# A change to a kernel

A Trainium2 kernel in raw Bass. Each change is traced through the code before it is run; then its result is given, and at the end why.

## The inputs

From the reference program:

~~~python
kernel_name = 'mk_prb_d1_jaxref_r8_8b841f'
~~~

The reference program's inputs, by name, type and shape:

~~~text
L0_attn_x: float32 [4, 1024, 128]
L0_attn_W_in: float32 [128, 128]
L0_attn_Kx: float32 [64, 1, 3]
L0_attn_Kz: float32 [64, 1, 3]
L0_attn_W_xproj: float32 [24, 64]
L0_attn_W_dt: float32 [64, 8]
L0_attn_b_dt: float32 [64]
L0_attn_A_log: float32 [64, 8]
L0_attn_D: float32 [64]
L0_attn_W_out: float32 [128, 128]
L0_ffn_w12: float32 [8, 512, 128]
L0_ffn_w3: float32 [8, 128, 256]
L0_ffn_gate_w: float32 [8, 128]
~~~

## The kernel

This version passes the check below. Parts that the changes do not touch are left out, as marked.

~~~python
from contextlib import ExitStack
import concourse.bass as bass
from concourse import mybir
ALU = mybir.AluOpType
ACT = mybir.ActivationFunctionType
AX_X = mybir.AxisListType.X
F32 = mybir.dt.float32
F32R = mybir.dt.float32r
P = 128
GROUP = 512
TILES = GROUP // P
LN_EPS = 1e-5
CLIP_MIN = 1e-4
# ... lines 14 to 21 stand in the diff
        self.sem, self.per, self.base = sem, per, base
    def at(self, window, done):
        return window * self.per + (self.base + done)
def mixer_moe_kernel(nc, x, w_in_t, conv_taps, wx_bc_t, wx_dt, w_dt_t, b_dt, a_log, d_skip, w_out_y, w_out_yz,
                     w12_t, w3_t, gate_t, select, ident, rank_key, out):
    BATCHES, L, D = x.shape
    GROUPS = L // GROUP
    EXPERTS, H2 = w12_t.shape[1:]
    HB = H2 // 2 // P
    UNITS = EXPERTS
    HALVES = HB
    INNER = w_out_yz.shape[0] // 2
    NJ = a_log.shape[1]
# ... lines 35 to 37 left out
    x_v = x.rearrange("b (g t p) d -> b g p t d", g=GROUPS, p=P)
    out_v = out.rearrange("b (g t p) d -> b g p t d", g=GROUPS, p=P)
    with ExitStack() as ctx:
        def sb(name, shape, dt=F32):
            return ctx.enter_context(nc.sbuf_tensor(name, shape, dt))
        def stage(name, per, base=0):
            return Stage(ctx.enter_context(nc.semaphore(name)), per, base)
        def event(name):
            return ctx.enter_context(nc.semaphore(name))
        w12_f = sb("w12_f", [P, EXPERTS, H2])
        w12_hi = sb("w12_hi", [P, EXPERTS, H2], F32R)
        w12_lo = sb("w12_lo", [P, EXPERTS, H2], F32R)
        w3_sb = sb("w3_sb", [P, EXPERTS, HB, D])
# ... lines 51 to 60 left out
        taps = sb("taps", [P, 3])
# ... lines 62 to 73 left out
        wy_in = sb("wy_in", [P, D])
        wy_neg = sb("wy_neg", [P, D])
        wyz_in = sb("wyz_in", [P, D])
# ... lines 77 to 96 stand in the diff
        score = sb("score", [P, TILES, EXPERTS])
        score2 = sb("score2", [P, TILES, EXPERTS])
# ... lines 99 to 102 left out
        one_hot = [sb(f"one_hot{n}", [P, TILES, EXPERTS]) for n in range(2)]
        margin = sb("margin", [P, TILES])
        lean = sb("lean", [P, TILES])
# ... lines 106 to 111 stand in the diff
        conv = sb("conv", [P, GROUP])
        xz = sb("xz", [P, GROUP])
        xx = sb("xx", [P, GROUP])
        bc = sb("bc", [P, GROUP])
        bc_r = sb("bc_r", [P, GROUP], F32R)
        pre = sb("pre", [INNER, GROUP])
        pre_exp = sb("pre_exp", [INNER, GROUP])
        delta = sb("delta", [P, GROUP])
        decay = [sb(f"decay{j}", [P, GROUP]) for j in range(NJ)]
        bx = [sb(f"bx{j}", [P, GROUP]) for j in range(NJ)]
        state = [[sb(f"state{s}{j}", [P, GROUP]) for j in range(NJ)] for s in range(2)]
        mix = sb("mix", [P, TILES, D])
        h_ps = [ctx.enter_context(nc.psum_tensor(f"h_ps{a}", [P, 2, GROUP], F32)) for a in range(2)]
        y_ps = [ctx.enter_context(nc.psum_tensor(f"y_ps{s}", [P, TILES, D], F32)) for s in range(2)]
        s_ps = [ctx.enter_context(nc.psum_tensor(f"s_ps{s}", [P, GROUP], F32)) for s in range(2)]
# ... lines 127 to 135 stand in the diff
        w12_hi_done = event("w12_hi_done")
        w12_lo_done = event("w12_lo_done")
# ... lines 138 to 143 left out
        bn_done = stage("bn_done", TILES, 2 * TILES)
        rstd_step = stage("rstd_step", RSTD_STEPS, 2 * RSTD_STEPS)
        xn_done = stage("xn_done", TILES, 2 * TILES)
        xt_full = stage("xt_full", 1, 2)
        xt_hi_done = stage("xt_hi_done", 1, 2)
        xt_lo_done = stage("xt_lo_done", 1, 2)
# ... lines 150 to 155 stand in the diff
        silu_done = stage("silu_done", UNITS * HALVES)
        hid_done = stage("hid_done", UNITS * HALVES, 2)
# ... lines 158 to 163 stand in the diff
        proj_full = stage("proj_full", 1)
        bc_tanh_done = stage("bc_tanh_done", 1)
# ... lines 166 to 172 stand in the diff
        bx_done = stage("bx_done", NJ)
        drive_done = stage("drive_done", NJ)
        scan_done = stage("scan_done", NJ)
        c_state_done = stage("c_state_done", NJ)
        state_sum_step = stage("state_sum_step", NJ - 1)
# ... lines 178 to 184 stand in the diff
            return s_ps[(g * len(USES) + USES.index(use)) % 2]
        def first_bank(use):
            return s_ps[FIRST_USES.index(use) % 2]
        def flat(t):
            return t[:, :, :].rearrange("p t d -> p (t d)")
        comb_ps = flat(y_ps[1])
        SMALL = ((id_sb, ident), (win_f, w_in_t), (gate_f, gate_t), (key_sb, rank_key))
        LATE = ((sel_f, select), (taps, conv_taps), (wx_dt_sb, wx_dt), (w_dt_sb, w_dt_t), (b_dt_sb, b_dt),
# ... lines 193 to 223 stand in the diff
                pool.sem_inc(st.sem, st.base)
            for s in range(2):
                pool.sem_inc(out_stored[s], 16)
            pool.sem_inc(xt_moved[0], 32)
            nc.gpsimd.memset(wp[:, :], 0.0).then_inc(consts_set, 1)
            nc.gpsimd.memset(power[:, :], -0.5).then_inc(consts_set, 1)
            nc.gpsimd.memset(quarter[:, :], 0.25).then_inc(consts_set, 1)
            nc.gpsimd.memset(h_in[0][:, 0:1], 0.0).then_inc(consts_set, 1)
            nc.gpsimd.memset(h_in[1][:, GROUP + 1:GROUP + 2], 0.0).then_inc(consts_set, 1)
            pool.wait_ge(consts_set, 5)
            def inverse_deviation(w):
                even, odd = bn[:, :, 0:3], bn[:, :, 3:6]
                pool.wait_ge(bn_done.sem, bn_done.at(w, TILES))
                nc.gpsimd.tensor_tensor(mean_sum[:, :], even[:, :, 1], odd[:, :, 1], ALU.add)
                nc.gpsimd.tensor_tensor(mean_gap[:, :], even[:, :, 1], odd[:, :, 1], ALU.subtract)
# ... lines 239 to 245 stand in the diff
                pool.wait_ge(rstd_step.sem, rstd_step.at(w, 3))
# ... lines 247 to 252 stand in the diff
                for g in range(GROUPS):
# ... lines 254 to 278 stand in the diff
        @block.scalar
        def _(act):
# ... lines 281 to 286 stand in the diff
                if halo:
                    nc.scalar.copy(h_in[0][:, GROUP + 1:GROUP + 2], ps[:, 0:1])
# ... lines 289 to 302 stand in the diff
            act.wait_ge(late_loaded, 16 * len(LATE))
            nc.scalar.copy(sel_r[INNER:P, :, :], sel_f[INNER:P, :, :]).then_inc(sel_done, 1)
# ... lines 305 to 313 left out
            nc.scalar.activation(a_ln[:, :], a_exp[:, :], ACT.Ln, bias=1.0).then_inc(a_act_step, 1)
            nc.scalar.preload_act_table_set("silu_and_others")
            for e in range(1, EXPERTS):
# ... lines 317 to 326 stand in the diff
                    def conv_silu():
                        act.wait_ge(conv_stepped.sem, conv_stepped.at(w, 3))
                        nc.scalar.activation(xz[:, :], conv[:, :], ACT.Silu).then_inc(xz_done.sem, 1)
                        nc.scalar.activation(xx[0:INNER, :], conv[0:INNER, :], ACT.Silu).then_inc(xz_done.sem, 1)
                        nc.scalar.activation(xx[INNER:P, :], conv[0:INNER, :], ACT.Silu).then_inc(xz_done.sem, 1)
# ... lines 332 to 388 stand in the diff
                                                          in1=score[:, :, :], op0=ALU.mult, op1=ALU.add)
                elif n == MARGIN_STEP:
                    last = nc.vector.tensor_tensor(margin[:, :], top[0][:, :], top[1][:, :], ALU.subtract)
                elif n == 13:
                    nc.vector.tensor_tensor(both[:, :, :], one_hot[0][:, :, :], one_hot[1][:, :, :], ALU.add)
                    last = nc.vector.tensor_tensor(apart[:, :, :], one_hot[0][:, :, :], one_hot[1][:, :, :], ALU.subtract)
                elif n == 14:
                    dve.wait_ge(lean_done.sem, lean_done.at(w, 1))
                    last = nc.vector.scalar_tensor_tensor(out=leaned[:, :, :], in0=apart[:, :, :], scalar=0.5,
                                                          in1=wide(lean), op0=ALU.mult, op1=ALU.mult)
# ... lines 399 to 426 stand in the diff
                                           op0=ALU.mult, op1=ALU.max).then_inc(a_dve_step, 1)
            nc.vector.tensor_scalar(wy_neg[:, :], wy_in[:, :], -1.0, None, ALU.mult).then_inc(w_out_done, 1)
            nc.vector.tensor_scalar(wxz[0:INNER, :], wyz_in[0:INNER, :], d_sb[:, 0:1], None, ALU.mult).then_inc(w_out_done, 1)
            nc.vector.tensor_copy(wxz[INNER:P, :], wyz_in[INNER:P, :]).then_inc(w_out_done, 1)
            dve.wait_ge(a_act_step, 2)
            nc.vector.scalar_tensor_tensor(out=a_sum[:, :], in0=a_in[:, :], scalar=0.0, in1=a_ln[:, :],
                                           op0=ALU.max, op1=ALU.add).then_inc(a_dve_step, 1)
            dve.wait_ge(a_dve_step, 2)
            nc.vector.tensor_scalar(a_neg[:, :], a_sum[:, :], A_MIN, -1.0, ALU.add, ALU.mult).then_inc(a_dve_step, 1)
            for e in range(1, EXPERTS):
# ... lines 437 to 449 stand in the diff
                        nc.vector.tensor_tensor(hid[u % 2][a][:, :], h_ps[a][:, 1, :], g_sb[a][:, :], ALU.mult).then_inc(hid_done.sem, 1)
                    def gate(u):
                        dve.wait_ge(y_full.sem, y_full.at(w, u + 1))
                        dve.wait_ge(acc_done.sem, acc_done.at(w, u - 1 if u > 1 else u - 2))
                        if u == 0:
                            dve.wait_ge(gate_stepped.sem, gate_stepped.at(w - 2, GATE_STEPS))
# ... lines 456 to 463 stand in the diff
                                                           in1=conv[:, :], op0=ALU.mult, op1=ALU.add).then_inc(conv_stepped.sem, 1)
                    def keep_pre():
                        dve.wait_ge(proj_full.sem, proj_full.at(w, 1))
# ... lines 467 to 474 stand in the diff
                    def b_times_x(j):
                        dve.wait_ge(bc_full.sem, bc_full.at(w, j + 1))
                        if j == 0:
# ... lines 478 to 488 stand in the diff
                        nc.vector.scalar_tensor_tensor(out=bx[j][:, :], in0=decay[j][:, :], scalar=1.0, in1=bx[j][:, :],
                                                       op0=ALU.subtract, op1=ALU.mult).then_inc(drive_done.sem, 1)
                    def scan(j):
                        dve.wait_ge(drive_done.sem, drive_done.at(w, j + 1))
                        first = 0.0 if g == 0 else state[0][j][:, GROUP - 1:GROUP]
                        nc.vector.tensor_tensor_scan(state[g][j][:, :], decay[j][:, :], bx[j][:, :], first, ALU.mult, ALU.add).then_inc(scan_done.sem, 1)
                    def c_times_state(j):
# ... lines 496 to 553 stand in the diff
                pe.wait_ge(xn_done.sem, xn_done.at(w, TILES))
                for t in range(TILES):
                    last = nc.tensor.transpose(ps[:, t * P:(t + 1) * P], xn[:, t, :], id_sb[:, :])
# ... lines 557 to 561 left out
            def scores(w, hi, lo, ps):
                pe.wait_ge(xt_lo_done.sem, xt_lo_done.at(w, 1))
                for t in range(TILES):
                    c = slice(t * P, (t + 1) * P)
                    last = three_pass(ps[:, t * EXPERTS:(t + 1) * EXPERTS], hi[:, c], lo[:, c],
                                      gate_hi[:, :], gate_lo[:, :])
                last.then_inc(score_full.sem, 1)
            def project_in(w, hi, lo, ps):
                three_pass(ps[:, :], win_hi[:, :], win_lo[:, :], hi[:, :], lo[:, :]).then_inc(h_in_full.sem, 1)
            pe.wait_ge(small_loaded, 16 * len(SMALL))
            transpose_xn(-2, first_bank("xt-2"))
# ... lines 573 to 579 stand in the diff
            project_in(-1, new_hi, new_lo, first_bank("h_in-1"))
            pe.wait_ge(late_loaded, 16 * len(LATE))
# ... lines 582 to 588 stand in the diff
                for g in range(GROUPS):
                    w = i * GROUPS + g
                    def hidden(u, a):
                        if g == 0 and a == 0:
                            pe.wait_ge(w12_lo_done, u + 1)
                        if u == 0 and a == 0:
                            pe.wait_ge(xt_moved[g], 32 * i + 32)
                        pe.wait_ge(hid_done.sem, hid_done.at(w, HALVES * u + a - 1))
                        for part in range(2):
                            c = slice((part * HALVES + a) * P, (part * HALVES + a + 1) * P)
# ... lines 599 to 606 stand in the diff
                            for a in range(HALVES):
                                last = nc.tensor.matmul(y_ps[u % 2][:, t, :], hid[u % 2][a][:, t * P:(t + 1) * P], w3_sb[:, u, a, :],
                                                        start=(a == 0), stop=(a == HALVES - 1))
                        last.then_inc(y_full.sem, 1)
                    def project():
                        pe.wait_ge(xz_done.sem, xz_done.at(w, 1))
                        nc.tensor.matmul(bank(g, "proj")[:, :], wp[:, :], xz[0:INNER, :], start=True, stop=True).then_inc(proj_full.sem, 1)
                    def spread(n):
                        if n == 0:
                            pe.wait_ge(bc_split.sem, bc_split.at(w, 2))
# ... lines 617 to 626 stand in the diff
                            pe.wait_ge(c_state_done.sem, c_state_done.at(w, n - NJ - 1))
                        nc.tensor.matmul(bank(g, f"bc{n}")[:, :], sel_r[INNER:P, n, :], bc_r[INNER:P, :], start=True, stop=True).then_inc(bc_full.sem, 1)
                    def project_out():
                        pe.wait_ge(state_sum_step.sem, state_sum_step.at(w, 3))
                        for t in range(TILES):
                            c = slice(t * P, (t + 1) * P)
                            nc.tensor.matmul(bank(g, "mix")[:, c], bx[0][:, c], wy_neg[:, :], start=True, stop=False)
# ... lines 634 to 666 stand in the diff
def kernel(**inputs):
# ... lines 668 to 678 left out
    experts, d, hidden = w3.shape
    nj = dstate * inner // P
    a_log = arr("L0_attn_A_log").T.reshape(nj, P).T
    taps = np.concatenate([arr("L0_attn_Kx")[:, 0, :], arr("L0_attn_Kz")[:, 0, :]], axis=0)
# ... lines 683 to 715 left out
~~~

## The check

Each version is built for the chip and then run in the instruction-level simulator with its race detector on. The run must end, and the outputs must be finite and agree with the reference within bounds. A version can fail by a data race, a semaphore race, a deadlock, NaN or inf, wrong values, a read of memory that it has not written, or a refusal by the build. The simulator fills memory that was never written with NaN and refuses most reads of bytes that still belong to an earlier tile.

## Change 1, to the kernel above

~~~diff
--- before.py
+++ after.py
@@ -14,8 +14,8 @@
 A_MIN = 1e-4
 PRE_MAX = 20.0
 LOWEST = -3.0e38
-GATE_STEPS = 16
-RSTD_STEPS = 5
+GATE_STEPS = 15
+RSTD_STEPS = 6
 MARGIN_STEP = 8
 class Stage:
     def __init__(self, sem, per, base=0):
@@ -77,20 +77,21 @@
         wxz = sb("wxz", [P, D])
         power = sb("power", [P, TILES])
         quarter = sb("quarter", [P, TILES])
-        x_sb = [sb(f"x_sb{s}", [P, TILES, D]) for s in range(2)]
+        WINDOWS = BATCHES * GROUPS
+        x_sb = sb("x_sb", [P, WINDOWS, TILES, D])
         xt_hi = [sb(f"xt_hi{s}", [P, GROUP], F32R) for s in range(2)]
         xt_lo = [sb(f"xt_lo{s}", [P, GROUP], F32R) for s in range(2)]
         new_hi = sb("new_hi", [P, GROUP], F32R)
         new_lo = sb("new_lo", [P, GROUP], F32R)
         gates = [sb(f"gates{s}", [P, TILES, EXPERTS]) for s in range(2)]
         h_in = [sb(f"h_in{s}", [P, GROUP + 2]) for s in range(2)]
-        acc = [sb(f"acc{s}", [P, TILES, D]) for s in range(2)]
         bn = sb("bn", [P, TILES, 6])
         mean_sum = sb("mean_sum", [P, TILES])
         mean_gap = sb("mean_gap", [P, TILES])
         gap_sq = sb("gap_sq", [P, TILES])
         square_sum = sb("square_sum", [P, TILES])
-        mean = sb("mean", [P, TILES])
+        neg_mean = sb("neg_mean", [P, TILES])
+        shift = sb("shift", [P, TILES])
         var_eps = sb("var_eps", [P, TILES])
         rstd = sb("rstd", [P, TILES])
         xn = sb("xn", [P, TILES, D])
@@ -106,6 +107,7 @@
         both = sb("both", [P, TILES, EXPERTS])
         apart = sb("apart", [P, TILES, EXPERTS])
         leaned = sb("leaned", [P, TILES, EXPERTS])
+        acc = [sb(f"acc{s}", [P, TILES, D]) for s in range(2)]
         g_sb = [sb(f"g_sb{a}", [P, GROUP]) for a in range(2)]
         hid = [[sb(f"hid{s}{a}", [P, GROUP]) for a in range(HALVES)] for s in range(2)]
         gated = [sb(f"gated{s}", [P, TILES, D]) for s in range(2)]
@@ -127,9 +129,9 @@
         small_loaded = event("small_loaded")
         late_loaded = event("late_loaded")
         w12_loaded = [event(f"w12_loaded{e}") for e in range(EXPERTS)]
-        w3_loaded = event("w3_loaded")
+        w3_loaded = [event(f"w3_loaded{e}") for e in range(EXPERTS)]
         xt_moved = [event(f"xt_moved{s}") for s in range(2)]
-        x_loaded = [event(f"x_loaded{s}") for s in range(2)]
+        x_loaded = [event(f"x_loaded{s}") for s in range(3)]
         consts_set = event("consts_set")
         win_hi_done = event("win_hi_done")
         win_lo_done = event("win_lo_done")
@@ -150,6 +152,7 @@
         score_full = stage("score_full", 1, 2)
         h_in_full = stage("h_in_full", 1, 2)
         h_in_done = stage("h_in_done", 1, 2)
+        score_kept = stage("score_kept", 1, 2)
         gate_stepped = stage("gate_stepped", GATE_STEPS, 2 * GATE_STEPS)
         lean_done = stage("lean_done", 1, 2)
         h_full = stage("h_full", UNITS * HALVES, 2)
@@ -158,6 +161,7 @@
         y_full = stage("y_full", UNITS, 2)
         gated_done = stage("gated_done", UNITS, 2)
         acc_done = stage("acc_done", UNITS + 1, 2)
+        acc_loaded = [event(f"acc_loaded{s}") for s in range(2)]
         out_stored = [event(f"out_stored{s}") for s in range(2)]
         conv_stepped = stage("conv_stepped", 3)
         xz_done = stage("xz_done", 3)
@@ -166,7 +170,7 @@
         pre_done = stage("pre_done", 1)
         bc_split = stage("bc_split", 2)
         bc_full = stage("bc_full", 2 * NJ)
-        softplus_step = stage("softplus_step", 3)
+        softplus_step = stage("softplus_step", 2)
         delta_done = stage("delta_done", 1)
         decay_done = stage("decay_done", NJ)
         clip_done = stage("clip_done", NJ)
@@ -178,7 +182,7 @@
         mix_full = stage("mix_full", 1)
         mix_done = stage("mix_done", 1, 1)
         block = ctx.enter_context(nc.Block())
-        USES = (["proj"] + [f"bc{n}" for n in range(NJ)] + ["xt", "score", "h_in"]
+        USES = (["proj", "bc0", "bc1", "xt", "bc2", "bc3", "score", "h_in"]
                 + [f"bc{n}" for n in range(NJ, 2 * NJ)] + ["mix"])
         FIRST_USES = ["xt-2", "score-2", "h_in-2", "xt-1", "score-1", "h_in-1"]
         def bank(g, use):
@@ -193,31 +197,38 @@
                 (a_in, a_log), (d_sb, d_skip), (wy_in, w_out_y), (wyz_in, w_out_yz), (wx_bc_sb, wx_bc_t))
         @block.sync
         def _(sp):
-            sp.dma_start(x_sb[0][:, :, :], x_v[0, 0]).then_inc(x_loaded[0], 16)
+            def load_expert(e):
+                sp.dma_start(w12_f[:, e, :], w12_t[:, e, :]).then_inc(w12_loaded[e], 16)
+                sp.dma_start(w3_sb[:, e, :, :], w3_t[:, e, :, :]).then_inc(w3_loaded[e], 16)
+            sp.dma_start(x_sb[:, 0, :, :], x_v[0, 0]).then_inc(x_loaded[0], 16)
             for dst, src in SMALL:
                 sp.dma_start(dst[:], src).then_inc(small_loaded, 16)
-            sp.dma_start(w12_f[:, 0, :], w12_t[:, 0, :]).then_inc(w12_loaded[0], 16)
+            sp.dma_start(x_sb[:, 1, :, :], x_v[0, 1]).then_inc(x_loaded[1], 16)
+            load_expert(0)
             for dst, src in LATE:
                 sp.dma_start(dst[:], src).then_inc(late_loaded, 16)
-            sp.dma_start(x_sb[1][:, :, :], x_v[0, 1]).then_inc(x_loaded[1], 16)
-            for e in range(1, EXPERTS):
-                sp.dma_start(w12_f[:, e, :], w12_t[:, e, :]).then_inc(w12_loaded[e], 16)
-            sp.dma_start(w3_sb[:, :, :, :], w3_t).then_inc(w3_loaded, 16)
+            load_expert(1)
+            for n in range(GROUPS, WINDOWS):
+                sp.dma_start(x_sb[:, n, :, :], x_v[n // GROUPS, n % GROUPS]).then_inc(x_loaded[2], 16)
+            for e in range(2, EXPERTS):
+                load_expert(e)
             with sp.Fori(0, BATCHES) as i:
                 for g in range(GROUPS):
                     w = i * GROUPS + g
+                    sp.wait_ge(x_loaded[2], 16 * (WINDOWS - GROUPS))
+                    sp.wait_ge(x_loaded[g], 16)
+                    sp.wait_ge(out_stored[g], 16 * i + 16)
+                    sp.dma_start(acc[g][:, :, :], x_sb[:, w, :, :]).then_inc(acc_loaded[g], 16)
                     sp.wait_ge(xt_lo_done.sem, xt_lo_done.at(w - 1, 1))
                     sp.wait_ge(h_full.sem, h_full.at(w, 0))
                     sp.dma_start(xt_hi[1 - g][:, :].bitcast(F32), new_hi[:, :].bitcast(F32)).then_inc(xt_moved[1 - g], 16)
                     sp.dma_start(xt_lo[1 - g][:, :].bitcast(F32), new_lo[:, :].bitcast(F32)).then_inc(xt_moved[1 - g], 16)
-                    sp.wait_ge(acc_done.sem, acc_done.at(w, 1))
-                    sp.dma_start(x_sb[g][:, :, :], x_v[(i + 1) % BATCHES, g]).then_inc(x_loaded[g], 16)
                     sp.wait_ge(acc_done.sem, acc_done.at(w, UNITS + 1))
                     sp.dma_start(out_v[i, g], acc[g][:, :, :]).then_inc(out_stored[g], 16)
             for g in range(GROUPS):
                 sp.wait_ge(out_stored[g], 16 * (BATCHES + 1))
-                sp.wait_ge(x_loaded[g], 16 * (BATCHES + 1))
             sp.wait_ge(xt_moved[0], 32 * (BATCHES + 1))
+            sp.wait_ge(xt_moved[1], 32 * BATCHES)
         @block.gpsimd
         def _(pool):
             for st in (h_full, hid_done, y_full, gated_done, acc_done, mix_done):
@@ -239,7 +250,7 @@
                 nc.gpsimd.tensor_tensor(square_sum[:, :], even[:, :, 2], odd[:, :, 2], ALU.add).then_inc(rstd_step.sem, 1)
                 pool.wait_ge(rstd_step.sem, rstd_step.at(w, 1))
                 nc.gpsimd.tensor_tensor(gap_sq[:, :], mean_gap[:, :], mean_gap[:, :], ALU.mult)
-                nc.gpsimd.tensor_scalar(mean[:, :], mean_sum[:, :], 0.5, 0.0, ALU.mult, ALU.add)
+                nc.gpsimd.tensor_scalar(neg_mean[:, :], mean_sum[:, :], -0.5, 0.0, ALU.mult, ALU.add)
                 nc.gpsimd.tensor_scalar(square_sum[:, :], square_sum[:, :], 1.0 / D, LN_EPS, ALU.mult, ALU.add).then_inc(rstd_step.sem, 1)
                 pool.wait_ge(rstd_step.sem, rstd_step.at(w, 2))
                 nc.gpsimd.tensor_tensor(gap_sq[:, :], gap_sq[:, :], quarter[:, :], ALU.mult).then_inc(rstd_step.sem, 1)
@@ -247,6 +258,8 @@
                 nc.gpsimd.tensor_tensor(var_eps[:, :], square_sum[:, :], gap_sq[:, :], ALU.add).then_inc(rstd_step.sem, 1)
                 pool.wait_ge(rstd_step.sem, rstd_step.at(w, 4))
                 nc.gpsimd.tensor_tensor(rstd[:, :], var_eps[:, :], power[:, :], ALU.pow).then_inc(rstd_step.sem, 1)
+                pool.wait_ge(rstd_step.sem, rstd_step.at(w, 5))
+                nc.gpsimd.tensor_tensor(shift[:, :], neg_mean[:, :], rstd[:, :], ALU.mult).then_inc(rstd_step.sem, 1)
             inverse_deviation(-2)
             inverse_deviation(-1)
             with pool.Fori(0, BATCHES) as i:
@@ -254,25 +267,33 @@
                     w = i * GROUPS + g
                     def add_expert(u):
                         pool.wait_ge(gated_done.sem, gated_done.at(w, u + 1))
-                        if u == 0:
-                            pool.wait_ge(out_stored[g], i * 16 + 16)
+                        if u > 0:
+                            pool.wait_ge(acc_done.sem, acc_done.at(w, u))
                         else:
-                            pool.wait_ge(acc_done.sem, acc_done.at(w, u))
-                        nc.gpsimd.tensor_tensor(flat(acc[g]), flat(acc[g] if u else x_sb[g]), flat(gated[u % 2]),
+                            pool.wait_ge(acc_loaded[g], 16 * i + 16)
+                        nc.gpsimd.tensor_tensor(flat(acc[g]), flat(acc[g]), flat(gated[u % 2]),
                                                 ALU.add).then_inc(acc_done.sem, 1)
-                    def sum_pair(p):
-                        pool.wait_ge(c_state_done.sem, c_state_done.at(w, 2 * p + 2))
-                        nc.gpsimd.tensor_tensor(bx[2 * p][:, :], bx[2 * p][:, :], bx[2 * p + 1][:, :],
-                                                ALU.add).then_inc(state_sum_step.sem, 1)
+                    def add_tile(j):
+                        pool.wait_ge(c_state_done.sem, c_state_done.at(w, j + 1))
+                        if j > 1:
+                            pool.wait_ge(state_sum_step.sem, state_sum_step.at(w, j - 1))
+                        nc.gpsimd.tensor_tensor(bx[0][:, :], bx[0][:, :], bx[j][:, :], ALU.add).then_inc(state_sum_step.sem, 1)
+                    def clip_decay(j):
+                        nc.gpsimd.tensor_scalar(decay[j][:, :], decay[j][:, :], CLIP_MIN, 1.0, ALU.max, ALU.min).then_inc(clip_done.sem, 1)
+                    inverse_deviation(w)
                     for u in range(UNITS):
-                        if u == 3:
-                            inverse_deviation(w)
+                        if u == 2:
+                            pool.wait_ge(decay_done.sem, decay_done.at(w, NJ))
                         if u == 6:
-                            sum_pair(0)
-                            sum_pair(1)
-                            pool.wait_ge(state_sum_step.sem, state_sum_step.at(w, 2))
-                            nc.gpsimd.tensor_tensor(bx[0][:, :], bx[0][:, :], bx[2][:, :], ALU.add).then_inc(state_sum_step.sem, 1)
+                            add_tile(1)
+                            add_tile(2)
+                            add_tile(3)
                         add_expert(u)
+                        if u == 2:
+                            clip_decay(0)
+                            clip_decay(1)
+                            clip_decay(2)
+                            clip_decay(3)
                     pool.wait_ge(mix_done.sem, mix_done.at(w, 1))
                     pool.wait_ge(acc_done.sem, acc_done.at(w, UNITS))
                     nc.gpsimd.tensor_tensor(flat(acc[g]), flat(acc[g]), flat(mix), ALU.add).then_inc(acc_done.sem, 1)
@@ -281,6 +302,16 @@
             def keep_xt_hi(w, hi, ps):
                 act.wait_ge(xt_full.sem, xt_full.at(w, 1))
                 nc.scalar.copy(hi[:, :], ps[:, :]).then_inc(xt_hi_done.sem, 1)
+            def normalise(w, x_ap):
+                act.wait_ge(rstd_step.sem, rstd_step.at(w, RSTD_STEPS))
+                for t in range(TILES):
+                    nc.scalar.activation(xn[:, t, :], x_ap[:, t, :], ACT.Identity, bias=shift[:, t:t + 1],
+                                         scale=rstd[:, t:t + 1]).then_inc(xn_done.sem, 1)
+            def keep_scores(w, ps, first=False):
+                act.wait_ge(score_full.sem, score_full.at(w, 1))
+                if not first:
+                    act.wait_ge(gate_stepped.sem, gate_stepped.at(w - 1, GATE_STEPS))
+                nc.scalar.copy(flat(score), ps[:, 0:TILES * EXPERTS]).then_inc(score_kept.sem, 1)
             def keep_h_in(w, slot, ps, halo):
                 act.wait_ge(h_in_full.sem, h_in_full.at(w, 1))
                 last = nc.scalar.copy(h_in[slot][:, 1:GROUP + 1], ps[:, :])
@@ -289,14 +320,17 @@
                     last = nc.scalar.copy(h_in[1][:, 0:1], h_in[0][:, GROUP:GROUP + 1])
                 last.then_inc(h_in_done.sem, 1)
             def lean_to_best(w):
-                act.wait_ge(gate_stepped.sem, gate_stepped.at(w, MARGIN_STEP + 1))
+                act.wait_ge(gate_stepped.sem, gate_stepped.at(w, MARGIN_STEP))
                 nc.scalar.activation(lean[:, :], margin[:, :], ACT.Tanh, scale=0.5).then_inc(lean_done.sem, 1)
+            normalise(-2, x_sb[:, 0])
             keep_xt_hi(-2, xt_hi[0], first_bank("xt-2"))
+            normalise(-1, x_sb[:, 1])
             act.wait_ge(small_loaded, 16 * len(SMALL))
             nc.scalar.copy(win_hi[:, :], win_f[:, :])
             nc.scalar.copy(gate_hi[:, :], gate_f[:, :]).then_inc(win_hi_done, 1)
             act.wait_ge(w12_loaded[0], 16)
             nc.scalar.copy(w12_hi[:, 0, :], w12_f[:, 0, :]).then_inc(w12_hi_done, 1)
+            keep_scores(-2, first_bank("score-2"), True)
             keep_h_in(-2, 0, first_bank("h_in-2"), False)
             keep_xt_hi(-1, new_hi, first_bank("xt-1"))
             keep_h_in(-1, 1, first_bank("h_in-1"), True)
@@ -317,10 +351,18 @@
                 act.wait_ge(w12_loaded[e], 16)
                 nc.scalar.copy(w12_hi[:, e, :], w12_f[:, e, :]).then_inc(w12_hi_done, 1)
             lean_to_best(-2)
+            keep_scores(-1, first_bank("score-1"))
             lean_to_best(-1)
             with act.Fori(0, BATCHES) as i:
                 for g in range(GROUPS):
                     w = i * GROUPS + g
+                    new = ((i + 1) % BATCHES) * GROUPS + g
+                    def first_tap():
+                        act.wait_ge(h_in_done.sem, h_in_done.at(w - 1, 1))
+                        nc.scalar.activation(conv[:, :], h_in[g][:, 0:GROUP], ACT.Copy, scale=taps[:, 0:1]).then_inc(conv_stepped.sem, 1)
+                    def keep_mix():
+                        act.wait_ge(mix_full.sem, mix_full.at(w, 1))
+                        nc.scalar.copy(flat(mix), bank(g, "mix")[:, :]).then_inc(mix_done.sem, 1)
                     def silu(u, a):
                         act.wait_ge(h_full.sem, h_full.at(w, HALVES * u + a + 1))
                         nc.scalar.activation(g_sb[a][:, :], h_ps[a][:, 0, :], ACT.Silu).then_inc(silu_done.sem, 1)
@@ -332,57 +374,55 @@
                     def bc_tanh():
                         act.wait_ge(proj_full.sem, proj_full.at(w, 1))
                         nc.scalar.activation(bc[INNER:P, :], bank(g, "proj")[INNER:P, :], ACT.Tanh).then_inc(bc_tanh_done.sem, 1)
+                        act.wait_ge(bc_tanh_done.sem, bc_tanh_done.at(w, 1))
+                        nc.scalar.copy(bc_r[INNER:P, :], bc[INNER:P, :]).then_inc(bc_split.sem, 1)
                     def softplus():
                         act.wait_ge(pre_done.sem, pre_done.at(w, 1))
                         nc.scalar.activation(pre_exp[:, :], pre[:, :], ACT.Exp).then_inc(softplus_step.sem, 1)
                         act.wait_ge(softplus_step.sem, softplus_step.at(w, 1))
-                        nc.scalar.activation(delta[0:INNER, :], pre_exp[:, :], ACT.Ln, bias=1.0).then_inc(softplus_step.sem, 1)
-                        nc.scalar.activation(delta[INNER:P, :], pre_exp[:, :], ACT.Ln, bias=1.0).then_inc(softplus_step.sem, 1)
+                        nc.scalar.activation(pre_exp[:, :], pre_exp[:, :], ACT.Ln, bias=1.0).then_inc(softplus_step.sem, 1)
                     def decay_exp():
                         act.wait_ge(delta_done.sem, delta_done.at(w, 1))
                         for j in range(NJ):
                             nc.scalar.activation(decay[j][:, :], delta[:, :], ACT.Exp, scale=a_neg[:, j:j + 1]).then_inc(decay_done.sem, 1)
+                    first_tap()
                     for u in range(UNITS):
                         silu(u, 0)
                         if u == 0:
                             conv_silu()
                         silu(u, 1)
+                        if u == 0:
+                            normalise(w, x_sb[:, new])
                         if u == 1:
                             bc_tanh()
                         if u == 2:
                             nc.scalar.preload_act_table_set("natural_log_exp_and_others")
                             softplus()
+                            act.wait_ge(xt_moved[1 - g], 32 * (i + 1 + g))
+                            keep_xt_hi(w, new_hi, bank(g, "xt"))
                             decay_exp()
                             nc.scalar.preload_act_table_set("silu_and_others")
-                        if u == 4:
-                            act.wait_ge(xt_moved[1 - g], 32 * (i + 1 + g))
-                            keep_xt_hi(w, new_hi, bank(g, "xt"))
-                        if u == 5:
+                        if u == 3:
+                            keep_scores(w, bank(g, "score"))
                             keep_h_in(w, g, bank(g, "h_in"), g == 1)
-                        if u == 7:
+                        if u == 6:
                             lean_to_best(w)
+                    keep_mix()
         @block.vector
         def _(dve):
-            def statistics(w, slot, loads):
-                dve.wait_ge(x_loaded[slot], loads * 16)
+            def statistics(w, x_ap):
                 for t in range(TILES):
-                    nc.vector.bn_stats(bn[:, t, :], x_sb[slot][:, t, :]).then_inc(bn_done.sem, 1)
-            def normalise(w, slot):
-                dve.wait_ge(rstd_step.sem, rstd_step.at(w, RSTD_STEPS))
-                for t in range(TILES):
-                    nc.vector.tensor_scalar(xn[:, t, :], x_sb[slot][:, t, :], mean[:, t:t + 1], rstd[:, t:t + 1],
-                                            ALU.subtract, ALU.mult).then_inc(xn_done.sem, 1)
+                    nc.vector.bn_stats(bn[:, t, :], x_ap[:, t, :]).then_inc(bn_done.sem, 1)
             def keep_xt_lo(w, hi, lo, ps):
                 dve.wait_ge(xt_hi_done.sem, xt_hi_done.at(w, 1))
                 nc.vector.tensor_tensor(lo[:, :], ps[:, :], hi[:, :].bitcast(F32), ALU.subtract).then_inc(xt_lo_done.sem, 1)
             def wide(t):
                 return t[:, :].unsqueeze(2).to_broadcast([P, TILES, EXPERTS])
-            def gate_step(w, slot, ps, n):
-                if n == 0:
-                    dve.wait_ge(score_full.sem, score_full.at(w, 1))
-                    last = nc.vector.tensor_copy(flat(score), ps[:, 0:TILES * EXPERTS])
+            def gate_step(w, slot, n):
+                if n == 1:
+                    dve.wait_ge(score_kept.sem, score_kept.at(w, 1))
                 else:
-                    dve.wait_ge(gate_stepped.sem, gate_stepped.at(w, n))
+                    dve.wait_ge(gate_stepped.sem, gate_stepped.at(w, n - 1))
                 k, from_, m = (0, score, n - 1) if n < 6 else (1, score2, n - 7 if n < 9 else n - 8)
                 if n == 6:
                     last = nc.vector.scalar_tensor_tensor(out=score2[:, :, :], in0=one_hot[0][:, :, :], scalar=LOWEST,
@@ -399,28 +439,28 @@
                 elif n == 15:
                     last = nc.vector.scalar_tensor_tensor(out=gates[slot][:, :, :], in0=both[:, :, :], scalar=0.5,
                                                           in1=leaned[:, :, :], op0=ALU.mult, op1=ALU.add)
-                elif n > 0 and m == 0:
+                elif m == 0:
                     last = nc.vector.tensor_reduce(top[k][:, :], from_[:, :, :], AX_X, ALU.max)
-                elif n > 0 and m == 1:
+                elif m == 1:
                     last = nc.vector.tensor_tensor(hit[k][:, :, :], from_[:, :, :], wide(top[k]), ALU.is_equal)
-                elif n > 0 and m == 2:
+                elif m == 2:
                     last = nc.vector.tensor_tensor(keyed[k][:, :, :], hit[k][:, :, :], key_sb[:, :, :], ALU.mult)
-                elif n > 0 and m == 3:
+                elif m == 3:
                     last = nc.vector.tensor_reduce(key_max[k][:, :], keyed[k][:, :, :], AX_X, ALU.max)
-                elif n > 0 and m == 4:
+                elif m == 4:
                     last = nc.vector.tensor_tensor(one_hot[k][:, :, :], keyed[k][:, :, :], wide(key_max[k]), ALU.is_equal)
                 last.then_inc(gate_stepped.sem, 1)
-            statistics(-2, 0, 1)
-            normalise(-2, 0)
+            dve.wait_ge(x_loaded[0], 16)
+            statistics(-2, x_sb[:, 0])
+            dve.wait_ge(x_loaded[1], 16)
+            dve.wait_ge(rstd_step.sem, 1)
+            statistics(-1, x_sb[:, 1])
             keep_xt_lo(-2, xt_hi[0], xt_lo[0], first_bank("xt-2"))
             dve.wait_ge(win_hi_done, 1)
             nc.vector.tensor_tensor(win_lo[:, :], win_f[:, :], win_hi[:, :].bitcast(F32), ALU.subtract)
             nc.vector.tensor_tensor(gate_lo[:, :], gate_f[:, :], gate_hi[:, :].bitcast(F32), ALU.subtract).then_inc(win_lo_done, 1)
             dve.wait_ge(w12_hi_done, 1)
             nc.vector.tensor_tensor(w12_lo[:, 0, :], w12_f[:, 0, :], w12_hi[:, 0, :].bitcast(F32), ALU.subtract).then_inc(w12_lo_done, 1)
-            statistics(-1, 1, 1)
-            normalise(-1, 1)
-            gate_step(-2, 0, first_bank("score-2"), 0)
             keep_xt_lo(-1, new_hi, new_lo, first_bank("xt-1"))
             dve.wait_ge(late_loaded, 16 * len(LATE))
             nc.vector.scalar_tensor_tensor(out=a_abs[:, :], in0=a_in[:, :], scalar=-1.0, in1=a_in[:, :],
@@ -437,13 +477,14 @@
                 dve.wait_ge(w12_hi_done, e + 1)
                 nc.vector.tensor_tensor(w12_lo[:, e, :], w12_f[:, e, :], w12_hi[:, e, :].bitcast(F32), ALU.subtract).then_inc(w12_lo_done, 1)
                 for n in range(2 * e - 1, 2 * e + 1):
-                    gate_step(-2, 0, None, n)
-            gate_step(-2, 0, None, 15)
-            for n in range(GATE_STEPS):
-                gate_step(-1, 1, first_bank("score-1"), n)
+                    gate_step(-2, 0, n)
+            gate_step(-2, 0, GATE_STEPS)
+            for n in range(1, GATE_STEPS + 1):
+                gate_step(-1, 1, n)
             with dve.Fori(0, BATCHES) as i:
                 for g in range(GROUPS):
                     w = i * GROUPS + g
+                    new = ((i + 1) % BATCHES) * GROUPS + g
                     def product(u, a):
                         dve.wait_ge(silu_done.sem, silu_done.at(w, HALVES * u + a + 1))
                         dve.wait_ge(y_full.sem, y_full.at(w, u - 1))
@@ -456,8 +497,6 @@
                         nc.vector.tensor_tensor(gated[u % 2][:, :, :], y_ps[u % 2][:, :, :],
                                                 gates[g][:, :, u].unsqueeze(2).to_broadcast([P, TILES, D]), ALU.mult).then_inc(gated_done.sem, 1)
                     def convolve():
-                        dve.wait_ge(h_in_done.sem, h_in_done.at(w - 1, 1))
-                        nc.vector.tensor_scalar(conv[:, :], h_in[g][:, 0:GROUP], taps[:, 0:1], None, ALU.mult).then_inc(conv_stepped.sem, 1)
                         for k in range(1, 3):
                             dve.wait_ge(conv_stepped.sem, conv_stepped.at(w, k))
                             nc.vector.scalar_tensor_tensor(out=conv[:, :], in0=h_in[g][:, k:k + GROUP], scalar=taps[:, k:k + 1],
@@ -467,8 +506,6 @@
                         nc.vector.tensor_scalar(pre[:, :], bank(g, "proj")[0:INNER, :], b_dt_sb[:, 0:1], PRE_MAX,
                                                 ALU.add, ALU.min).then_inc(pre_done.sem, 1)
                     def split_bc():
-                        dve.wait_ge(bc_tanh_done.sem, bc_tanh_done.at(w, 1))
-                        nc.vector.tensor_copy(bc_r[INNER:P, :], bc[INNER:P, :]).then_inc(bc_split.sem, 1)
                         dve.wait_ge(bc_split.sem, bc_split.at(w, 1))
                         nc.vector.tensor_tensor(bc_r[INNER + 32:P, :], bc[INNER + 32:P, :], bc_r[INNER + 32:P, :].bitcast(F32),
                                                 ALU.subtract).then_inc(bc_split.sem, 1)
@@ -478,11 +515,9 @@
                             dve.wait_ge(xz_done.sem, xz_done.at(w, 3))
                         nc.vector.tensor_tensor(bx[j][:, :], bank(g, f"bc{j}")[:, :], xx[:, :], ALU.mult).then_inc(bx_done.sem, 1)
                     def clip_delta():
-                        dve.wait_ge(softplus_step.sem, softplus_step.at(w, 3))
-                        nc.vector.tensor_scalar(delta[:, :], delta[:, :], CLIP_MIN, 1.0, ALU.max, ALU.min).then_inc(delta_done.sem, 1)
-                    def clip_decay(j):
-                        dve.wait_ge(decay_done.sem, decay_done.at(w, j + 1))
-                        nc.vector.tensor_scalar(decay[j][:, :], decay[j][:, :], CLIP_MIN, 1.0, ALU.max, ALU.min).then_inc(clip_done.sem, 1)
+                        dve.wait_ge(softplus_step.sem, softplus_step.at(w, 2))
+                        nc.vector.tensor_scalar(delta[0:INNER, :], pre_exp[:, :], CLIP_MIN, 1.0, ALU.max, ALU.min)
+                        nc.vector.tensor_scalar(delta[INNER:P, :], pre_exp[:, :], CLIP_MIN, 1.0, ALU.max, ALU.min).then_inc(delta_done.sem, 1)
                     def negative_drive(j):
                         dve.wait_ge(clip_done.sem, clip_done.at(w, j + 1))
                         dve.wait_ge(bx_done.sem, bx_done.at(w, j + 1))
@@ -496,58 +531,60 @@
                         dve.wait_ge(bc_full.sem, bc_full.at(w, NJ + j + 1))
                         dve.wait_ge(scan_done.sem, scan_done.at(w, j + 1))
                         nc.vector.tensor_tensor(bx[j][:, :], bank(g, f"bc{NJ + j}")[:, :], state[g][j][:, :], ALU.mult).then_inc(c_state_done.sem, 1)
-                    def keep_mix():
-                        dve.wait_ge(mix_full.sem, mix_full.at(w, 1))
-                        nc.vector.tensor_copy(flat(mix), bank(g, "mix")[:, :]).then_inc(mix_done.sem, 1)
                     def new_gate(first, end):
                         for n in range(first, end):
-                            gate_step(w, g, bank(g, "score"), n)
+                            gate_step(w, g, n)
                     convolve()
+                    dve.wait_ge(x_loaded[2], 16 * (WINDOWS - GROUPS))
+                    statistics(w, x_sb[:, new])
                     for u in range(UNITS):
+                        if u == 3:
+                            keep_xt_lo(w, new_hi, new_lo, bank(g, "xt"))
+                            b_times_x(2)
+                            gate(2)
+                            b_times_x(3)
                         product(u, 0)
                         if u == 2:
                             b_times_x(0)
+                        if u == 4:
+                            negative_drive(0)
+                        if u == 5:
+                            scan(1)
+                        if u == 6:
+                            c_times_state(0)
+                        if u == 7:
+                            c_times_state(3)
+                        product(u, 1)
+                        if u == 1:
+                            keep_pre()
+                        if u == 2:
+                            b_times_x(1)
+                        if u == 4:
+                            scan(0)
+                        if u == 5:
+                            negative_drive(2)
                         if u == 6:
                             c_times_state(1)
-                        product(u, 1)
-                        if u == 2:
-                            b_times_x(1)
-                        if u > 0:
+                        if u in (1, 2, 4, 5, 6, 7):
                             gate(u - 1)
                         if u == 1:
-                            keep_pre()
                             split_bc()
                         if u == 2:
                             clip_delta()
-                            b_times_x(2)
-                            b_times_x(3)
-                            statistics(w, g, i + 2)
-                        if u == 3:
-                            for j in range(NJ):
-                                clip_decay(j)
-                            normalise(w, g)
-                            negative_drive(0)
+                        if u == 4:
                             negative_drive(1)
-                        if u == 4:
-                            scan(0)
-                            keep_xt_lo(w, new_hi, new_lo, bank(g, "xt"))
-                            scan(1)
-                            negative_drive(2)
+                            new_gate(1, 4)
                         if u == 5:
-                            new_gate(0, 1)
+                            scan(2)
                             negative_drive(3)
-                            c_times_state(0)
-                            scan(2)
                             scan(3)
                         if u == 6:
                             c_times_state(2)
-                            c_times_state(3)
-                            new_gate(1, 8)
+                            new_gate(4, 9)
                         if u == 7:
-                            new_gate(8, 14)
-                            keep_mix()
+                            new_gate(9, 14)
                     gate(UNITS - 1)
-                    new_gate(14, GATE_STEPS)
+                    new_gate(14, GATE_STEPS + 1)
         @block.tensor
         def _(pe):
             def transpose_xn(w, ps):
@@ -573,7 +610,7 @@
             pe.wait_ge(win_lo_done, 1)
             scores(-2, xt_hi[0], xt_lo[0], first_bank("score-2"))
             project_in(-2, xt_hi[0], xt_lo[0], first_bank("h_in-2"))
-            pe.wait_ge(gate_stepped.sem, gate_stepped.at(-2, 1))
+            pe.wait_ge(score_kept.sem, score_kept.at(-2, 1))
             transpose_xn(-1, first_bank("xt-1"))
             pe.wait_ge(h_in_done.sem, h_in_done.at(-2, 1))
             scores(-1, new_hi, new_lo, first_bank("score-1"))
@@ -582,7 +619,7 @@
             nc.tensor.matmul(comb_ps[0:INNER, 0:INNER], wx_dt_sb[:, :], w_dt_sb[:, :], start=True, stop=True).then_inc(w_comb_full, 1)
             pe.wait_ge(wp_done, 1)
             pe.wait_ge(h_in_done.sem, h_in_done.at(-1, 1))
-            pe.wait_ge(gate_stepped.sem, gate_stepped.at(-1, 1))
+            pe.wait_ge(score_kept.sem, score_kept.at(-1, 1))
             pe.wait_ge(sel_done, 1)
             pe.wait_ge(w_out_done, 3)
             with pe.Fori(0, BATCHES) as i:
@@ -599,8 +636,8 @@
                             last = three_pass(h_ps[a][:, part, :], w12_hi[:, u, c], w12_lo[:, u, c], xt_hi[g][:, :], xt_lo[g][:, :])
                         last.then_inc(h_full.sem, 1)
                     def expert_out(u):
-                        if g == 0 and u == 0:
-                            pe.wait_ge(w3_loaded, 16)
+                        if g == 0:
+                            pe.wait_ge(w3_loaded[u], 16)
                         pe.wait_ge(hid_done.sem, hid_done.at(w, HALVES * (u + 1)))
                         pe.wait_ge(gated_done.sem, gated_done.at(w, u - 1))
                         for t in range(TILES):
@@ -617,10 +654,12 @@
                             pe.wait_ge(mix_done.sem, mix_done.at(w - 1, 1))
                         elif n == 1:
                             pe.wait_ge(pre_done.sem, pre_done.at(w, 1))
-                        elif n < NJ:
-                            pe.wait_ge(bx_done.sem, bx_done.at(w, n - 1))
+                        elif n == 2:
+                            pe.wait_ge(bx_done.sem, bx_done.at(w, 2))
+                        elif n == 3:
+                            pe.wait_ge(xt_lo_done.sem, xt_lo_done.at(w, 1))
                         elif n == NJ:
-                            pe.wait_ge(gate_stepped.sem, gate_stepped.at(w, 1))
+                            pe.wait_ge(score_kept.sem, score_kept.at(w, 1))
                         elif n == NJ + 1:
                             pe.wait_ge(h_in_done.sem, h_in_done.at(w, 1))
                         else:
@@ -634,33 +673,35 @@
                             last = nc.tensor.matmul(bank(g, "mix")[:, c], xz[:, c], wxz[:, :], start=False, stop=True)
                         last.then_inc(mix_full.sem, 1)
                     for u in range(UNITS):
-                        if u == 4:
-                            pe.wait_ge(bx_done.sem, bx_done.at(w, NJ - 1))
+                        if u == 3:
+                            pe.wait_ge(bx_done.sem, bx_done.at(w, 1))
                             transpose_xn(w, bank(g, "xt"))
-                        if u == 5:
-                            pe.wait_ge(bx_done.sem, bx_done.at(w, NJ))
-                            scores(w, new_hi, new_lo, bank(g, "score"))
-                            project_in(w, new_hi, new_lo, bank(g, "h_in"))
                         hidden(u, 0)
                         if u == 1:
                             project()
+                        if u == 2:
+                            spread(0)
+                        if u == 6:
+                            spread(NJ + 1)
+                        if u == 7:
+                            spread(NJ + 3)
+                        hidden(u, 1)
+                        if u == 2:
+                            spread(1)
+                        if u == 3:
+                            spread(2)
+                        if u > 0:
+                            expert_out(u - 1)
+                        if u == 3:
+                            spread(3)
+                            pe.wait_ge(bx_done.sem, bx_done.at(w, 3))
+                            scores(w, new_hi, new_lo, bank(g, "score"))
+                            pe.wait_ge(bx_done.sem, bx_done.at(w, 4))
+                            project_in(w, new_hi, new_lo, bank(g, "h_in"))
+                        if u == 5:
+                            spread(NJ)
                         if u == 6:
                             spread(NJ + 2)
-                        hidden(u, 1)
-                        if u == 2:
-                            spread(2)
-                        if u == 6:
-                            spread(NJ + 3)
-                        if u > 0:
-                            expert_out(u - 1)
-                        if u == 1:
-                            spread(0)
-                            spread(1)
-                        if u == 2:
-                            spread(3)
-                        if u == 5:
-                            spread(NJ)
-                            spread(NJ + 1)
                         if u == 7:
                             project_out()
                     expert_out(UNITS - 1)
~~~

### Trace

1. Hunks in order.
   - Constants: `GATE_STEPS` 16→15, `RSTD_STEPS` 5→6.
   - Buffers: `x_sb` becomes one tensor holding every window. `mean` becomes `neg_mean` plus `shift`. `acc` moves.
   - Semaphores: `w3_loaded` is per expert, `x_loaded` has three entries, `score_kept` and `acc_loaded` are new, `softplus_step` drops to 2 per window.
   - `USES` is reordered over the two `s_ps` banks.
   - sync: loads are reordered, x is copied into `acc` by DMA, and the last waits change.
   - gpsimd: a sixth statistics step, `add_expert`, `add_tile`, `clip_decay`, and `inverse_deviation(w)` moved to the top.
   - scalar: takes over `normalise`, `keep_scores`, `first_tap`, `keep_mix` and the `bc_r` copy; `keep_xt_hi` moves to u=2.
   - vector: loses those, and `statistics` moves to the window's start.
   - tensor: new waits and a new order of bank users.

2. Gate counts. Steps are now 1..15. Step 1 waits on `score_kept`; step n waits on `gate_stepped` n-1. `lean_to_best` waits on `MARGIN_STEP` = 8, the count after the eighth step, the one that writes `margin`. Step 14 waits on `lean_done`. At startup scalar reaches `lean_to_best(-2)` before `keep_scores(-1)`, which needs 15 steps of window -2. Vector reaches step 14 at e=7, after all `w12_hi_done` increments, so no cycle arises. This closes.

3. PSUM banks. With 13 uses and g=0: proj 0, bc0 1, bc1 0, xt 1, bc2 0, bc3 1, score 0, h_in 1, bc4 0, bc5 1, bc6 0, bc7 1, mix 0. Each successor in a bank needs the previous reader's signal.
   - bc0 waits on `mix_done` of w-1, whose mix had that bank.
   - bc1 waits on `pre_done`; scalar's tanh read of proj lies before `bc_split` 2, which bc0 awaited.
   - xt waits on `bx_done` 1, bc2 on 2, bc3 on `xt_lo_done`, score on `bx_done` 3, h_in on 4.
   - bc4 waits on `score_kept`, bc5 on `h_in_done`, bc6 and bc7 on `c_state_done` 1 and 2, mix on `state_sum_step` 3.
   
   For g=1 every parity flips, and proj takes bank 1, last used by bc7 of the window before, read before that window's `project_out`. The banks close.

4. Could u=3 deadlock? Vector begins with `keep_xt_lo`, needing `xt_hi_done`. Scalar copies it at the end of u=2, after `softplus`, needing tensor's transpose, which needs `bx_done` 1 from vector's u=2. Vector's `b_times_x(2)` needs `spread(2)`, behind `hidden(3,1)`, which waits for `hid_done` 6, the products through u=2. `gate(2)` needs `expert_out(2)`, which also needs 6. `spread(3)` needs `xt_lo_done`, already given. `decay_exp` follows and feeds gpsimd's wait for `decay_done` NJ before `add_expert(2)`. `gate(2)` needs only `acc_done` 1, so the chain advances.

5. sync and `acc`. `out_stored[g]` starts at 16, so the first copy into `acc[g]` passes `16 * i + 16`; later trips await the previous store. `add_expert(0)` awaits `acc_loaded[g]` at 16, 32 and so on. x windows 0 and 1 have their own semaphores; the rest share `x_loaded[2]`, whose only awaited value is the full total, so no intermediate count is used. This closes.

6. Moved statistics consumers: who protects `rstd` and `shift`? Before, vector ran `statistics(-2)`, `normalise(-2)`, and only later `statistics(-1)`. So `bn_done` of window -1 came behind the vector instructions reading `mean` and `rstd`, and gpsimd's `inverse_deviation(-1)` could not overwrite them early. Now scalar's `normalise` reads `bias=shift[:, t:t + 1]` and `scale=rstd[:, t:t + 1]`, and vector runs `statistics(-2, ...)`, then `dve.wait_ge(x_loaded[1], 16)`, `dve.wait_ge(rstd_step.sem, 1)`, `statistics(-1, ...)`.

7. The numbers at startup. The base of `rstd_step` is 12, so window -2 covers values 1..6. Value 1 follows the three gpsimd reads of `bn`, so vector's wait protects `bn` only. At 6, scalar may start four `activation` instructions of `normalise(-2)`. On gpsimd, `inverse_deviation(-1)` follows directly, with its first wait on `bn_done.at(-1, TILES)` = 8. Those eight increments come from vector alone, four for each window, and need nothing from scalar.

8. Does another wait in the function hold gpsimd back? The later ones are `rstd_step.at(-1, 1)` to `at(-1, 5)`, values 7 to 11, all incremented by gpsimd itself. No wait on `xn_done` stands there. So the `ALU.pow` into `rstd[:, :]` and the multiply into `shift[:, :]` for window -1 are unordered with scalar's reads for window -2. Both buffers are single. The Trainium skill's architecture page states that engines run in parallel and meet only through semaphores, so scalar's position in its queue protects nothing.

9. Could x's load order close it in time? `x_sb[:, 1]` arrives after the small loads, which may give scalar slack. A DMA's completion is not an edge from scalar, however; `x_loaded[1]` says nothing of `normalise(-2)`. A race detector that goes by ordering reports the pair whatever the timing.

10. The same pair in the loop, w=0 onward. `inverse_deviation(w)` waits on `bn_done` of w, posted after vector finished the gate steps of w-1, and step 1 of those waited on `score_kept`, which comes after scores, transpose and `xn_done` of w-1. There the order closes; only the startup pair is open. `xn` itself closes too: `normalise(-1)` follows `keep_xt_hi(-2)`, which awaited `xt_full`.

11. Other moved pieces. `first_tap` rewrites `conv` only after scalar's own Silu reads and vector's last use through `mix`. `clip_delta` reads `pre_exp` after the in-place Ln, at `softplus_step` 2. `add_tile` runs a serial chain to 3, the value `project_out` awaits. These show no fault.

12. The steps and banks hold, but the prologue lost the edge that kept gpsimd's second `rstd`/`shift` write behind the first `normalise`. That is unordered on every schedule, ahead of the main loop, so a data race is forecast, with wrong values only a timing-dependent consequence.

Verdict before the run: it fails with a data race (chance of passing: 6 in 100).

### Result

The version failed with a data race.

~~~text
RaceCondition: Single-core race (core 0)
WRITE(rstd) without proper synchronization with prior op READ(rstd) which is Activation instruction #1, but this WRITE is only synchronized with Activation instructions through #0.
Prior Instruction I-480 : ACT Activation wait:S[rstd_step]>=6 out=[dt.float32@xn_set:[[512, 128], [1, 128]]] in=[dt.float32@x_sb_set:[[4096, 128], [1, 128]], dt.float32@shift_set:[[4, 128], [1, 1]], dt.float32@rstd_set:[[4, 128], [1, 1]], 0] func=ActivationFunctionType.Identity  update:S[xn_done]++1
Current Instruction I-215 :  PL TensorTensor wait:S[rstd_step]>=10 out=[dt.float32@rstd_set:[[4, 128], [1, 4]]] in=[dt.float32@var_eps_set:[[4, 128], [1, 4]], dt.float32@power_set:[[4, 128], [1, 4]]] op=AluOpType.pow  update:S[rstd_step]++1
~~~

## Trying a fix

Steps 6 to 8 found this: I-215 is gpsimd's `ALU.pow` for window -1, awaiting only `rstd_step` 10; I-480 is scalar's `normalise(-2)` read at 6. A wait on `xn_done` 4 between the two startup calls supplies the edge, for `shift` too; step 10 closes the loop.

~~~diff
--- before.py
+++ after.py
@@ -262,4 +262,5 @@
                 nc.gpsimd.tensor_tensor(shift[:, :], neg_mean[:, :], rstd[:, :], ALU.mult).then_inc(rstd_step.sem, 1)
             inverse_deviation(-2)
+            pool.wait_ge(xn_done.sem, xn_done.at(-2, TILES))
             inverse_deviation(-1)
             with pool.Fori(0, BATCHES) as i:
~~~

`xn_done.at(-2, TILES)` is -8 + 8 + 4 = 4, so all four reads of `rstd` and `shift` precede the second writes. No cycle arises: `normalise(-2)` needs only `rstd_step` 6, already posted by gpsimd. The four increments of window -1 follow the counted ones on scalar and are safe for the wait. The remaining risk is a second fault in the large change, hidden by this early race. Chance of passing: 84 in 100.

The patched version passed the check.

The run confirms that one wait closes the startup pair and that no further fault shows in the rest of the change; the patched version was not run on a chip. The patch cures the fault. It gives up some overlap: gpsimd's earlier steps for window -1, which touch neither `rstd` nor `shift`, now also wait for `normalise(-2)`, while a wait just before the `ALU.pow` would leave them free. No other place needs mending, and no run tested any hunk alone.

## Why change 1 failed

The Trainium skill's architecture page gives the rule: engines synchronise only through semaphores, and unsynchronised access to the same memory is a real hazard. Before the change the `bn_done` counts of window -1 came from vector behind its own `normalise(-2, 0)`, so they also vouched for the reads; after it they vouch for the statistics alone. A chip could compute wrong values if gpsimd gets ahead; this was not run.

The trace in hindsight. The forecast was right, by the right cause. Steps 6 to 8 decided it: the removed vector order, gpsimd's own counts 7 to 11, and no wait on `xn_done`. Recounted, `bn_done.at(-1, TILES)` is -4 + 8 + 4 = 8, and the bank list, the gate count 8 and the `acc_loaded` values also hold.

The result settles step 9's doubt: load order supplies no edge, and the detector named the pair. Step 10 called the startup pair the only open one. The patched version bears this out, since it adds its wait at startup alone, leaves the loop as it was, and passes.

To carry over. When a reader of a single buffer moves to another engine, list the waits that its old queue order gave the next writer, and check the back-to-back prologue calls apart from the loop.
